# A change to a kernel

A Trainium2 kernel in raw Bass. Each change is traced through the code before it is run; then its result is given, and at the end why.

## The inputs

From the reference program:

~~~python
kernel_name = 'mk_xattn_ffn_d1_seqx_r4_3d6867'
~~~

The reference program's inputs, by name, type and shape:

~~~text
x: float32 [8, 512, 256]
ctx_1024: float32 [8, 512, 256]
L0_xattn_w_sim: float32 [768]
L0_xattn_b_sim: float32 [1]
L0_xattn_W_qv: float32 [1024, 256]
L0_xattn_b_qv: float32 [256]
L0_ffn_ln_g: float32 [256]
L0_ffn_ln_b: float32 [256]
L0_ffn_Wq: float32 [256, 1024]
L0_ffn_Wk: float32 [256, 1024]
L0_ffn_Wv: float32 [256, 1024]
L0_ffn_q_scale: float32 [16, 1, 64]
L0_ffn_k_scale: float32 [16, 1, 64]
L0_ffn_Wo: float32 [1024, 256]
L0_ffn_gate_w: float32 [256, 8]
L0_ffn_gate_b: float32 [8]
L0_ffn_w1: float32 [8, 256, 1024]
L0_ffn_b1: float32 [8, 1024]
L0_ffn_w2: float32 [8, 1024, 256]
L0_ffn_b2: float32 [8, 256]
~~~

## The kernel

This version passes the check below. Parts that the changes do not touch are left out, as marked.

~~~python
from contextlib import ExitStack
import concourse.bass as bass
from concourse import mybir
f32 = mybir.dt.float32
f32r = mybir.dt.float32r
bf16 = mybir.dt.bfloat16
ALU = mybir.AluOpType
ACT = mybir.ActivationFunctionType
AX = mybir.AxisListType
P = 128
CHUNKS, ROWS, D = 8, 512, 256
TT = ROWS // P
KT = D // P
HEADS, DH = 16, 64
PAIRS = HEADS // 2
E, FF = 8, 1024
EPS = 1e-5
QK_SCALE = 10.0
# ... lines 19 to 24 stand in the diff
    with ctx:
        rows = ctx.enter_context(nc.sbuf_tensor("param_rows", [N_COLS, P], f32))
        cols_ps = ctx.enter_context(nc.psum_tensor("psum_columns", [P, 512], f32))
        sem = lambda name: ctx.enter_context(nc.semaphore(name))
# ... lines 29 to 31 left out
        block = ctx.enter_context(nc.Block())
        @block.sync
        def _(sp):
            for at, src, n in ((COL_WSIM, w_sim, 6), (COL_G, ln_g, 2), (COL_B, ln_b, 2)):
                sp.dma_start(rows[at:at + n, :], src.rearrange("(r p) -> r p", p=P)).then_inc(rows_loaded, 16)
            for at, src in ((COL_QS, q_scale), (COL_KS, k_scale)):
                sp.dma_start(rows[at:at + PAIRS, :], src.rearrange("(r h) a d -> r (h a d)", h=2)).then_inc(rows_loaded, 16)
            sp.dma_start(rows[COL_B1:N_COLS, :], b1.rearrange("e (f p) -> (e f) p", p=P)).then_inc(rows_loaded, 16)
        @block.gpsimd
        def _(pool):
            nc.gpsimd.memset(ident[:, :], 0.0).then_inc(ident_zero, 1)
            nc.gpsimd.memset(ones[:, :], 1.0).then_inc(consts_done, 1)
            nc.gpsimd.memset(neg_half[:, :], -0.5).then_inc(consts_done, 1)
            nc.gpsimd.memset(T["mask"][:, :], 0.0).then_inc(ident_zero, 1)
            pool.wait_ge(ident_zero, 2)
            nc.gpsimd.affine_select(out=T["mask"][:, :], in_=T["mask"][:, :], compare_op=ALU.is_ge, fill=MASKED,
                                    base=0, pattern=[[-1, P]], channel_multiplier=1).then_inc(ident_done, 1)
            nc.gpsimd.affine_select(out=ident[:, :], in_=ident[:, :], compare_op=ALU.not_equal, fill=1.0,
                                    base=0, pattern=[[-1, P]], channel_multiplier=1).then_inc(ident_done, 1)
        @block.scalar
        def _(act):
            act.dma_start(T["gate_w"][:, :, :], gate_w.rearrange("(k p) e -> p k e", p=P)).then_inc(gate_loaded, 16)
            act.dma_start(T["gate_b"][:, :], gate_b.unsqueeze(0)).then_inc(gate_loaded, 16)
            act.wait_ge(gate_loaded, 32)
        @block.tensor
        def _(pe):
            pe.wait_ge(rows_loaded, 96)
            pe.wait_ge(ident_done, 2)
            nc.tensor.transpose(cols_ps[:, 0:N_COLS], rows[:, :], ident[0:N_COLS, 0:N_COLS]).then_inc(cols_ready, 1)
        @block.vector
        def _(dve):
            dve.wait_ge(cols_ready, 1)
            nc.vector.tensor_copy(columns[:, :], cols_ps[:, 0:N_COLS]).then_inc(cols_done, 1)
            dve.wait_ge(cols_done, 1)
            nc.vector.scalar_tensor_tensor(out=T["qk_scale"][:, :], in0=columns[:, COL_QS:COL_QS + PAIRS],
                                           scalar=QK_SCALE, in1=columns[:, COL_KS:COL_KS + PAIRS],
                                           op0=ALU.mult, op1=ALU.mult).then_inc(cols_done, 1)
            dve.wait_ge(ident_done, 2)
            nc.vector.tensor_copy(T["ident_b"][:, :], ident[:, :]).then_inc(cols_done, 1)
            dve.wait_ge(consts_done, 2)
def cross_attention_phase(nc, T, x, context, W_qv, b_qv, b_sim, Wq, Wk, Wv, Wo, x1_dram):
    ident, ones, neg_half, columns = T["ident"], T["ones"], T["neg_half"], T["columns"]
    hT_all, self_raw = T["hT_all"], T["self_raw"]
    ctx = ExitStack()
    with ctx:
        sb = lambda name, shape, dt=f32: ctx.enter_context(nc.sbuf_tensor(name, shape, dt))
        pair = lambda name, shape: (sb(name + "_hi", shape, f32r), sb(name + "_lo", shape, f32r))
        sem = lambda name: ctx.enter_context(nc.semaphore(name))
# ... lines 80 to 129 left out
        cx_loaded, w_loaded, qkv_loaded = sem("cx_loaded"), sem("wqv_loaded"), sem("qkv_loaded")
# ... lines 131 to 146 left out
            sem, ("hc_ready", "binv_done", "hc_done", "wmix_done", "wmix_hi", "wmix_split"))
        x1_ready, x1_done, x1_stats, x1_mv, x1_var, x1_rstd, h_done, hT_ready, hT_done, x1_stored = map(
            sem, ("x1_ready", "x1_done", "x1_stats", "x1_mv", "x1_var", "x1_rstd", "h_done", "hT_ready", "hT_done", "x1_stored"))
# ... lines 150 to 156 stand in the diff
            step(CHUNKS - 2, CHUNKS - 1, None, 0)
            step(CHUNKS - 1, None, None, 1)
        @block.sync
        def _(sp):
            def load(q):
                sp.wait_ge(enc_done, q)
                sp.wait_ge(xb_done, q)
                sp.dma_start(xr[:, :, :], x[bass.ds(q, 1), :, :].rearrange("c (t p) d -> p (c t) d", p=P)).then_inc(x_loaded, 16)
# ... lines 165 to 171 stand in the diff
            def prepare(q):
                pool.wait_ge(enc_var, q + 1)
                nc.gpsimd.tensor_tensor(rstd[:, :], veps[:, :], neg_half[:, 0:TT], ALU.pow).then_inc(enc_rstd, 1)
            def with_bias(q, odd, first):
                pool.wait_ge(x_loaded, q * 16 + 16)
                if not first:
                    pool.wait_ge(x1_done, q * 4 - 4)
                nc.gpsimd.tensor_tensor(xb[odd][:, :, :], xr[:, :, :],
                                        bqv_rows[:, :].unsqueeze(1).to_broadcast([P, TT, D]), ALU.add).then_inc(xb_done, 1)
            def step(m, n, q, odd):
                if n is not None:
                    pool.wait_ge(cx_hi, n + 1)
                    nc.gpsimd.tensor_tensor(cx_s[1][:, :, :], cx[:, :, :], cx_s[0][:, :, :].bitcast(f32),
                                            ALU.subtract).then_inc(cx_split, 1)
                if m is not None:
                    for k in range(KT):
                        pool.wait_ge(prod_hi, m * 2 + (k + 1))
                        nc.gpsimd.tensor_tensor(prod_s[1][:, k, :], prod[:, k, :], prod_s[0][:, k, :].bitcast(f32),
                                                ALU.subtract).then_inc(prod_split, 1)
                if q is not None:
                    prepare(q)
                if m is not None:
                    pool.wait_ge(x1_var, m + 1)
                    nc.gpsimd.tensor_tensor(rstd1[:, :], veps1[:, :], neg_half[:, 0:TT], ALU.pow).then_inc(x1_rstd, 1)
                    pool.dma_start(x1_dram[bass.ds(m, 1), :, :, :].rearrange("c t p d -> p (c t) d"),
                                   x1[:, :, :]).then_inc(x1_stored, 16)
                if q is not None:
                    with_bias(q, odd, m is None)
            prepare(0)
            pool.wait_ge(bias_loaded, 32)
            with_bias(0, 0, True)
            steps(nc.gpsimd, step)
            pool.wait_ge(x1_stored, 16 * CHUNKS)
        @block.scalar
        def _(act):
# ... lines 207 to 217 left out
            def step(m, n, q, odd):
# ... lines 219 to 271 left out
        def _(dve):
# ... lines 273 to 300 left out
            def step(m, n, q, odd):
# ... lines 302 to 377 left out
                if n is not None:
# ... lines 379 to 390 left out
                    for t in range(TT):
                        dve.wait_ge(pT_hi, n * 4 + (t + 1))
                        here = slice(t * P, (t + 1) * P)
# ... lines 394 to 413 left out
        def _(pe):
# ... lines 415 to 424 left out
            def features(m, t, odd):
                pe.wait_ge(x1_done, m * 4 + max(t - 1, 0))
                here = slice(t * P, (t + 1) * P)
# ... lines 428 to 432 left out
            def step(m, n, q, odd):
# ... lines 434 to 445 left out
                if m is not None:
# ... lines 447 to 449 left out
                    for k in range(KT):
                        cols = slice(k * P, (k + 1) * P)
                        products(HQ[:, k, :], range(TT), lambda a, j: cx_s[a][:, j, cols],
                                 lambda b, j: probT_s[b][:, j, :]).then_inc(hq_ready, 1)
                if n is not None:
# ... lines 455 to 457 left out
                    for t in range(TT):
# ... lines 459 to 462 left out
                        here = slice(t * P, (t + 1) * P)
# ... lines 464 to 481 left out
                if n is not None:
                    pe.wait_ge(mcol_done, n + 1)
                    nc.tensor.transpose(BATT[0:1, 8:8 + P], mcol[:, :], ident[:, :]).then_inc(mcolT_ready, 1)
# ... lines 485 to 507 left out
                if m is not None:
                    pe.wait_ge(h_done, m + 1)
                    pe.wait_ge(pT_split, m * 4 + 8 if n is not None else m * 4 + 4)
# ... lines 511 to 517 stand in the diff
    PC = 2 * DH
    U = 2 * TT
    BLOCKS = 13
    CU, CO, CT = PAIRS * U, PAIRS * 2, PAIRS * TT
    order = [(hh, t) for hh in range(2) for t in reversed(range(TT))]
    ctx = ExitStack()
    with ctx:
        sb = lambda name, shape, dt=f32: ctx.enter_context(nc.sbuf_tensor(name, shape, dt))
        split = lambda name, shape: (sb(name + "_hi", shape, f32r), sb(name + "_lo", shape, f32r))
        sem = lambda name: ctx.enter_context(nc.semaphore(name))
        with nc.sbuf_tensor("spare", [P, PAIRS, ROWS], f32) as spare:
# ... lines 529 to 534 stand in the diff
        qT_s = [split(f"qT_s{i}", [P, ROWS]) for i in range(2)]
        kT_s = [split(f"kT_s{i}", [P, ROWS]) for i in range(2)]
# ... lines 537 to 539 left out
        prob = sb("prob_b", [P, 2, ROWS])
        probT_s = [split(f"pT_s{i}", [P, BLOCKS, P]) for i in range(2)]
        scaled = sb("scaled", [P, ROWS])
# ... lines 543 to 548 left out
        g_exp = sb("g_exp", [P, TT, E])
        A = ctx.enter_context(nc.psum_tensor("psum_project", [P, 3, 512], f32))
# ... lines 551 to 556 stand in the diff
            sem, ("proj_ready", "qk_copied", "v_hi", "v_split", "sq_done", "ssq_sum", "ssq_done", "norm_pow", "k_done"))
        (qT_ready, qT_hi, qT_split, kT_ready, kT_hi, kT_split) = map(
# ... lines 559 to 561 left out
        (rinv_done, rinv_wide, rinv_kept, o_ready, o_scaled, o_hi, o_split, wo_ready, wo_copied) = map(
            sem, ("brinv_done", "rinv_wide", "rinv_kept", "o_ready", "o_scaled", "o_hi", "o_split", "wo_ready", "wo_copied"))
# ... lines 564 to 568 left out
        block = ctx.enter_context(nc.Block())
        def pairs(engine, begin, pair, finish, after):
            def chunk(c, more):
                g0 = c * PAIRS if isinstance(c, int) else engine.snap(c * PAIRS)
                pair(c, g0, 0, 0, True, False, True, True)
                with engine.Fori(0, 2) as i:
                    for step in (1, 2):
                        p = engine.snap(i * 2 + step)
                        pair(c, engine.snap(g0 + p), p, step % 2, False, False, True, True)
                for p in range(5, PAIRS):
                    fresh = p == PAIRS - 1
                    pair(c, plus(engine, g0, p), p, p % 2, False, fresh, more or not fresh, p < PAIRS - 2)
                finish(c, more)
            begin()
            chunk(0, True)
            with engine.Fori(1, CHUNKS - 1) as c:
                chunk(c, True)
            chunk(CHUNKS - 1, False)
            after(CHUNKS - 1)
        def plus(engine, g, n):
            return g + n if isinstance(g, int) else engine.snap(g + n)
# ... lines 590 to 595 stand in the diff
                if t == 0:
                    past(pool, exp_done, g * U - U)
                    past(pool, o_split, heads_split)
                pool.wait_ge(ssq_done, g * TT + (t + 1))
                nc.gpsimd.tensor_tensor(rnorm[odd][:, t, :, :], ssq[:, t, :, :],
                                        neg_half[:, 0:4].rearrange("p (a h) -> p a h", h=2), ALU.pow).then_inc(norm_pow, 1)
            def v_low(g, odd):
                pool.wait_ge(v_hi, g + 1)
                nc.gpsimd.tensor_tensor(v_s[odd][1][:, :, :], qkv[:, :, 2, :], v_s[odd][0][:, :, :].bitcast(f32),
                                        ALU.subtract).then_inc(v_split, 1)
            def attn_low(g, p, hh):
                pool.wait_ge(o_hi, g * 2 + (hh + 1))
                rows = slice(hh * DH, (hh + 1) * DH)
                nc.gpsimd.tensor_tensor(attnT_s[1][rows, bass.ds(p, 1), :], scaled[rows, :].unsqueeze(1),
                                        attnT_s[0][rows, bass.ds(p, 1), :].bitcast(f32), ALU.subtract).then_inc(o_split, 1)
            def begin():
                for t in range(TT):
                    powers(0, t, 0, 0)
                v_low(0, 0)
            def pair(c, g, p, odd, start, fresh, more, ahead):
                nxt = plus(pool, g, 1)
                if fresh:
                    pool.wait_ge(o_split, g * 2 - 1)
                    attn_low(g - 1, p - 1, 1)
                if more:
                    for t in range(TT):
                        powers(nxt, t, 1 - odd, g * 2 if start or fresh else g * 2 - 1)
                    v_low(nxt, 1 - odd)
                    pool.wait_ge(v_split, g + 2)
                if not start and not fresh:
                    attn_low(g - 1, p - 1, 1)
                past(pool, o_split, g * 2)
                attn_low(g, p, 0)
            def finish(c, more):
                pool.wait_ge(o_split, c * CO + CO)
                pool.wait_ge(n_var, c + 1)
                nc.gpsimd.tensor_tensor(rstd[:, :], veps[:, :], neg_half[:, 0:TT], ALU.pow).then_inc(n_rstd, 1)
            pairs(nc.gpsimd, begin, pair, finish, lambda c: None)
        @block.scalar
        def _(act):
            def split_h(c):
                past(act, proj_ready, c * CT)
                nc.scalar.activation(h_s[0][:, :, :], hT_all[:, bass.ds(c, 1), :, :].rearrange("p c k n -> p (c k) n"),
                                     ACT.Copy).then_inc(h_hi, 1)
            def from_projection(g, t):
# ... lines 641 to 644 left out
                act.wait_ge(proj_ready, g * TT + (t + 1))
                nc.scalar.activation(qkv[:, t, :, :], A[:, t % 3, 0:3 * PC].rearrange("p (a n) -> p a n", a=3), ACT.Copy).then_inc(qk_copied, 1)
# ... lines 647 to 649 left out
            def v_high(g, odd):
                past(act, o_ready, g * 2 - 2)
                act.wait_ge(qk_copied, g * TT + TT)
                nc.scalar.activation(v_s[odd][0][:, :, :], qkv[:, :, 2, :], ACT.Copy).then_inc(v_hi, 1)
            def q_high(g, p, odd):
                act.wait_ge(qT_ready, g + 1)
                past(act, s_ready, g * U - U)
                nc.scalar.activation(qT_s[odd][0][:, :], A[:, 1, :], ACT.Copy, scale=qk_scale[:, bass.ds(p, 1)]).then_inc(qT_hi, 1)
            def k_high(g, odd):
                act.wait_ge(kT_ready, g + 1)
                nc.scalar.activation(kT_s[odd][0][:, :], A[:, 2, :], ACT.Copy).then_inc(kT_hi, 1)
            def exponentials(g, u, odd):
                hh, t = order[u]
                past(act, pT_ready, g * U + (u - 1))
                act.wait_ge(nmax_done, g * U + (u + 1))
                n = (t + 1) * P
                nc.scalar.activation(prob[:, u % 2, 0:n], S[:, u % 2, 0:n], ACT.Exp, bias=nrowmax[:, u:u + 1],
                                     scale=rnorm[odd][:, t, 0, hh:hh + 1], accum_out=rowsum[:, u:u + 1]).then_inc(exp_done, 1)
            def probT_high(g, u):
                hh, t = order[u]
                if t == TT - 1:
                    past(act, o_ready, g * 2 + (hh - 1))
                act.wait_ge(pT_ready, g * U + (u + 1))
# ... lines 673 to 679 stand in the diff
            def attn_high(c, g, p, hh):
                past(act, wo_ready, c * TT)
                act.wait_ge(o_scaled, g * 2 + (hh + 1))
                rows = slice(hh * DH, (hh + 1) * DH)
                nc.scalar.activation(attnT_s[0][rows, bass.ds(p, 1), :], scaled[rows, :].unsqueeze(1), ACT.Copy).then_inc(o_hi, 1)
            def output_transposed(c, k):
                act.wait_ge(n_ready, c * KT + (k + 1))
                nc.scalar.activation(hT_now[:, k, :], O[:, :], ACT.Identity, scale=columns[:, COL_G + k:COL_G + k + 1],
# ... lines 688 to 691 left out
            def begin():
                for p in range(PAIRS):
# ... lines 694 to 696 left out
                    ins.then_inc(w_hi, 1)
# ... lines 698 to 703 left out
                nc.scalar.activation(wo_s[0][:, :, :], wo_raw, ACT.Copy).then_inc(wo_hi, 1)
# ... lines 705 to 755 left out
        def _(dve):
# ... lines 757 to 768 left out
            def key_norms(g, t, odd):
                dve.wait_ge(norm_pow, g * TT + (t + 1))
                here = qkv[:, t, 1, :].rearrange("p (h d) -> p h d", d=DH)
# ... lines 772 to 779 left out
            def maximum(g, u, odd):
                hh, t = order[u]
# ... lines 782 to 786 left out
            def probT_low(g, u):
                hh, t = order[u]
# ... lines 789 to 791 left out
            def inverse(g, hh):
                dve.wait_ge(exp_done, g * U + (hh + 1) * TT)
                half = slice(hh * TT, (hh + 1) * TT)
# ... lines 795 to 870 left out
            def finish(c, more):
# ... lines 872 to 889 left out
                for t in range(TT):
                    here = spare[:, 0:2, t * P:(t + 1) * P]
# ... lines 892 to 899 left out
        def _(pe):
# ... lines 901 to 930 left out
            def logits(g, u, odd):
                hh, t = order[u]
# ... lines 933 to 941 left out
                nc.tensor.matmul(S[:, u % 2, t * P:n], ident_b[:, :], mask[:, :], start=False, stop=True,
                                 skip_group_check=True).then_inc(s_ready, 1)
# ... lines 944 to 980 left out
            def gates(c):
                pe.wait_ge(hT_done, c * KT + KT)
                for t in range(TT):
                    here = slice(t * P, (t + 1) * P)
# ... lines 985 to 1038 left out
            def finish(c, more):
# ... lines 1040 to 1047 left out
                pe.wait_ge(o_split, c * CO + (CO - 2))
                pe.wait_ge(rinv_kept, c * CO + CO)
                for t in range(TT):
# ... lines 1051 to 1053 left out
                    for i, (a, b, p) in enumerate(steps):
                        if t == 0 and i == len(steps) - len(THREE):
                            pe.wait_ge(o_split, c * CO + CO)
# ... lines 1057 to 1066 left out
def experts_phase(nc, T, ln_g, ln_b, w1, b2, w2, x1_dram, out):
    hT_all, gate_all, columns = T["hT_all"], T["gate_all"], T["columns"]
    ident, neg_half = T["ident"], T["neg_half"]
    moe_sum = hT_all[:, :, :, :].rearrange("p c k n -> p c (k n)").rearrange("p c (t d) -> p c t d", d=D)
    KT, FT = D // P, FF // P
    LAST = E - 1
    ctx = ExitStack()
# ... lines 1074 to 1092 stand in the diff
        veps = sb("veps2", [P, TT], f32)
        rstd = sb("rstd2", [P, TT], f32)
        H = ctx.enter_context(nc.psum_tensor("psum_hid", [P, 4, 512], f32))
        O = ctx.enter_context(nc.psum_tensor("psum_out", [P, 4, 2, D], f32))
        w_loaded = sem("w_loaded")
        b2_loaded = sem("b2_loaded")
        norm_loaded = sem("norm_loaded")
        w_hi_done = sem("w_hi_done")
# ... lines 1101 to 1106 stand in the diff
        sum_begun = sem("sum_begun")
        hid_ready = sem("hid_ready")
        gelu_done = sem("gelu_done")
# ... lines 1110 to 1112 left out
        sum_done = sem("sum_done")
        x1_loaded = sem("x1_loaded")
        stats_done = sem("stats_done")
# ... lines 1116 to 1121 stand in the diff
        block = ctx.enter_context(nc.Block())
        def experts(engine, run):
            run(0, 0, True, False)
            with engine.Fori(0, (E - 2) // 2) as i:
# ... lines 1126 to 1148 stand in the diff
                    sp.wait_ge(x1_loaded, 16 * c)
                else:
                    sp.wait_ge(w_split, 8 * E)
                sp.dma_start(x1c[:, :, :], x1_dram[c, :, :, :].rearrange("t p d -> p t d")).then_inc(x1_loaded, 16)
                sp.wait_ge(y_done, c + 1)
                sp.dma_start(out[c, :, :].rearrange("(t p) d -> p t d", p=P), moe_sum[:, c, :, :]).then_inc(stored, 16)
            sp.wait_ge(stored, 16 * CHUNKS)
        @block.gpsimd
        def _(pool):
# ... lines 1158 to 1176 stand in the diff
                    if not first or f >= 2:
# ... lines 1178 to 1188 stand in the diff
            def split_weights(e, odd, i):
                cols = bass.ds(i * 512, 512)
                nc.vector.tensor_copy(w_hi[odd][:, cols], w_raw[:, cols]).then_inc(w_hi_done, 1)
# ... lines 1192 to 1210 stand in the diff
                dve.wait_ge(hid_hi_done, base + (f + 1))
                nc.vector.tensor_tensor(hid_lo[:, f % 4, :], hid[:, f % 2, :], hid_hi[:, f % 4, :].bitcast(f32),
                                        ALU.subtract).then_inc(hid_split, 1)
            def slot_free(base, f, begun):
                if begun or f >= 4:
# ... lines 1216 to 1221 stand in the diff
                for t in range(TT):
                    ins = nc.vector.scalar_tensor_tensor(
                        out=moe_sum[:, bass.ds(c, 1), t, :], in0=O[:, bass.ds(half + t // 2, 1), t % 2, :],
# ... lines 1225 to 1231 stand in the diff
                ins.then_inc(stats_done, 1)
                dve.wait_ge(stats_done, c + 1)
                for t in range(TT):
                    ins = nc.vector.bn_aggr(mv[:, t, :], bn[:, t, :])
# ... lines 1236 to 1258 stand in the diff
                        split_hidden(base, f)
                        if f == 1:
# ... lines 1261 to 1282 stand in the diff
                at = k * FF + f * P
                return (w_hi, w_lo)[half][odd][:, at:at + P]
            def weights2(odd, half, f):
                at = W1_COLS + f * D
                return (w_hi, w_lo)[half][odd][:, at:at + D]
            def up(odd, c, f, base):
# ... lines 1289 to 1291 left out
                for i, (a, b, k) in enumerate(steps):
                    ins = nc.tensor.matmul(H[:, f % 4, :], weights1(odd, a, k, f),
                                           (h_hi, h_lo)[b][:, bass.ds(c, 1), k, :],
                                           start=i == 0, stop=i == len(steps) - 1)
                ins.then_inc(hid_ready, 1)
            def down(odd, f, n):
                pe.wait_ge(hid_split, n * FT + (f + 1))
                half = n % 2 * 2
                for t in range(TT):
                    for i, (a, b) in enumerate(((0, 0), (1, 0), (0, 1))):
                        tokens = (hid_hi, hid_lo)[a][:, f % 4, t * P:(t + 1) * P]
                        ins = nc.tensor.matmul(O[:, bass.ds(half + t // 2, 1), t % 2, :], tokens, weights2(odd, b, f),
# ... lines 1304 to 1328 stand in the diff
                    base = pe.snap(n * FT)
                    for f in range(FT):
# ... lines 1331 to 1347 stand in the diff
            experts(nc.tensor, run)
def xattn_ffn_kernel(nc, x, context, w_sim, b_sim, W_qv, b_qv, ln_g, ln_b, Wq, Wk, Wv, q_scale, k_scale, Wo,
                     gate_w, gate_b, w1, b1, w2, b2, out):
    x1_dram = nc.dram_tensor("x1_kept", (CHUNKS, TT, P, D), f32, kind="Internal").ap()
    with ExitStack() as ctx:
        T = {}
        for name, shape, dt in (("hT_all", [P, CHUNKS, KT, ROWS], f32), ("gate_all", [P, CHUNKS, TT, E], f32),
                                ("columns", [P, N_COLS], f32), ("ident", [P, P], f32), ("ident_b", [P, P], bf16),
                                ("mask", [P, P], bf16), ("ones", [P, P], f32), ("neg_half", [P, 8], f32),
                                ("qk_scale", [P, PAIRS], f32), ("gate_w", [P, KT, E], f32), ("gate_b", [1, E], f32)):
            T[name] = ctx.enter_context(nc.sbuf_tensor(name, shape, dt))
        setup_phase(nc, T, w_sim, ln_g, ln_b, q_scale, k_scale, gate_w, gate_b, b1)
# ... lines 1360 to 1366 stand in the diff
        'L0_ffn_gate_w', 'L0_ffn_gate_b', 'L0_ffn_w1', 'L0_ffn_b1', 'L0_ffn_w2', 'L0_ffn_b2']
_OUTS = [((8, 512, 256), 'float32')]
# ... lines 1369 to 1386 left out
~~~

## The check

Each version is built for the chip and then run in the instruction-level simulator with its race detector on. The run must end, and the outputs must be finite and agree with the reference within bounds. A version can fail by a data race, a semaphore race, a deadlock, NaN or inf, wrong values, a read of memory that it has not written, or a refusal by the build. The simulator fills memory that was never written with NaN and refuses most reads of bytes that still belong to an earlier tile.

## Change 1, to the kernel above

~~~diff
--- before.py
+++ after.py
@@ -19,6 +19,11 @@
 MASKED = -1e30
 COL_WSIM, COL_G, COL_B, COL_QS, COL_KS, COL_B1 = 0, 6, 8, 10, 18, 26
 N_COLS = COL_B1 + E * FF // P
+def load_expert(queue, w_raw, w1, w2, e, loaded):
+    queue.dma_start(w_raw[:, 0:KT * FF].rearrange("p (k f) -> p k f", k=KT),
+                    w1[bass.ds(e, 1), :, :].rearrange("e (k p) f -> p (e k) f", p=P)).then_inc(loaded, 16)
+    queue.dma_start(w_raw[:, KT * FF:].rearrange("p (k f) -> p k f", k=FF // P),
+                    w2[bass.ds(e, 1), :, :].rearrange("e (k p) f -> p (e k) f", p=P)).then_inc(loaded, 16)
 def setup_phase(nc, T, w_sim, ln_g, ln_b, q_scale, k_scale, gate_w, gate_b, b1):
     ident, ones, neg_half, columns = T["ident"], T["ones"], T["neg_half"], T["columns"]
     ctx = ExitStack()
@@ -150,7 +155,9 @@
         block = ctx.enter_context(nc.Block())
         def steps(engine, step):
             step(None, 0, 1, 1)
-            with engine.Fori(0, (CHUNKS - 2) // 2) as i:
+            step(0, 1, 2, 0)
+            step(1, 2, 3, 1)
+            with engine.Fori(1, (CHUNKS - 2) // 2) as i:
                 for odd in range(2):
                     m = engine.snap(i * 2 + odd)
                     step(m, m + 1, m + 2, odd)
@@ -165,7 +172,8 @@
                 sp.wait_ge(cxT_ready, q * 2)
                 sp.wait_ge(cx_split, q)
                 sp.dma_start(cx[:, :, :], context[bass.ds(q, 1), :, :].rearrange("c (t p) d -> p (c t) d", p=P)).then_inc(cx_loaded, 16)
-            with sp.Fori(0, CHUNKS) as q:
+            load(0)
+            with sp.Fori(1, CHUNKS) as q:
                 load(q)
         @block.gpsimd
         def _(pool):
@@ -511,7 +519,7 @@
                     for k in range(KT):
                         transposes(k, [h[:, t, k * P:(k + 1) * P] for t in range(TT)]).then_inc(hT_ready, 1)
             steps(nc.tensor, step)
-def self_attention_phase(nc, T):
+def self_attention_phase(nc, T, w1, w2):
     ident, ident_b, mask, ones = T["ident"], T["ident_b"], T["mask"], T["ones"]
     neg_half, columns, qk_scale = T["neg_half"], T["columns"], T["qk_scale"]
     hT_all, gate_all, self_raw = T["hT_all"], T["gate_all"], T["self_raw"]
@@ -529,6 +537,8 @@
             pass
         attnT_s = split("attnT_s", [P, PAIRS, ROWS])
         hT_now = spare[:, 2:2 + KT, :]
+        with nc.sbuf_tensor("w_raw_early", [P, KT * FF + FF // P * D], f32) as w_raw_early:
+            pass
         wqkv_s = split("wqkv_s", [P, KT, PAIRS, 3, PC])
         wo_s = split("wo_s", [P, PAIRS, D])
         h_s = split("hT_s", [P, KT, ROWS])
@@ -551,6 +561,7 @@
         S = ctx.enter_context(nc.psum_tensor("psum_logits", [P, 2, 512], f32))
         PT = ctx.enter_context(nc.psum_tensor("psum_probT", [P, 2, 512], f32))
         O = ctx.enter_context(nc.psum_tensor("psum_attn", [P, 512], f32))
+        expert_loaded = sem("expert_loaded")
         (w_hi, w_split, wo_hi, wo_split, h_hi, h_split) = map(
             sem, ("sw_hi", "sw_split", "wo_hi", "wo_split", "bh_hi", "bh_split"))
         (proj_ready, qk_copied, v_hi, v_split, sq_done, ssq_sum, ssq_done, norm_pow, k_done) = map(
@@ -590,6 +601,11 @@
         def past(engine, semaphore, count):
             if not (isinstance(count, int) and count <= 0):
                 engine.wait_ge(semaphore, count)
+        @block.sync
+        def _(sp):
+            sp.wait_ge(proj_ready, CHUNKS * CT)
+            load_expert(sp, w_raw_early, w1, w2, 0, expert_loaded)
+            sp.wait_ge(expert_loaded, 32)
         @block.gpsimd
         def _(pool):
             def powers(g, t, odd, heads_split):
@@ -673,7 +689,7 @@
                 nc.scalar.activation(probT_s[hh][0][:, t:4 * t + 1:3, :], PT[:, u % 2, 0:(t + 1) * P]
                                      .rearrange("p (j i) -> p j i", i=P), ACT.Copy).then_inc(pT_hi, 1)
             def keep_inverses(g, hh):
-                past(act, o_split, g * 2 + (hh - 1))
+                past(act, o_split, g * 2 + (1 if hh else -1))
                 act.wait_ge(rinv_wide, g * 2 + (hh + 1))
                 rows = slice(hh * DH, (hh + 1) * DH)
                 nc.scalar.activation(scaled[rows, :], A[rows, 0, :], ACT.Copy).then_inc(rinv_kept, 1)
@@ -1074,19 +1090,20 @@
     with ctx:
         sb = lambda name, shape, dt: ctx.enter_context(nc.sbuf_tensor(name, shape, dt))
         sem = lambda name: ctx.enter_context(nc.semaphore(name))
-        h_hi = sb("h2T_hi", [P, CHUNKS, KT, ROWS], f32r)
-        h_lo = sb("h2T_lo", [P, CHUNKS, KT, ROWS], f32r)
         W1_COLS = KT * FF
         W_COLS = W1_COLS + FT * D
         w_hi = [sb(f"w_hi{i}", [P, W_COLS], f32r) for i in range(2)]
+        w_raw = sb("w_raw", [P, W_COLS], f32)
         w_lo = [sb(f"w_lo{i}", [P, W_COLS], f32r) for i in range(2)]
-        w_raw = sb("w_raw", [P, W_COLS], f32)
+        h_hi = sb("h2T_hi", [P, CHUNKS, KT, ROWS], f32r)
+        h_lo = sb("h2T_lo", [P, CHUNKS, KT, ROWS], f32r)
         g_rows, b_rows = sb("g_rows", [P, D], f32), sb("b_rows", [P, D], f32)
         b2_sb = sb("b2_sb", [E, D], f32)
         hid = sb("hid", [P, 2, ROWS], f32)
         hid_hi = sb("hid_hi", [P, 4, ROWS], f32r)
         hid_lo = sb("hid_lo", [P, 4, ROWS], f32r)
-        gT = hid[0:E, :, :]
+        g_now = sb("g_now", [P, TT, E], f32)
+        gT = sb("gT", [E, TT, P], f32)
         x1c = w_raw[:, 0:TT * D].rearrange("p (t d) -> p t d", d=D)
         bn = sb("bn2", [P, TT, 6], f32)
         mv = sb("mv2", [P, TT, 2], f32)
@@ -1101,6 +1118,7 @@
         w_split = sem("w_split")
         h_hi_done = sem("h_hi_done")
         h_split = sem("h_split")
+        g_copied = sem("g_copied")
         gT_ready = sem("gT_ready")
         gT_copied = sem("gT_copied")
         bias_ready = sem("bias_ready")
@@ -1116,6 +1134,7 @@
         mv_done = sem("mv_done")
         var_done = sem("var_done")
         rstd_done = sem("rstd_done")
+        norm_done = sem("norm_done")
         norm_step = sem("norm_step")
         y_done = sem("y_done")
         stored = sem("stored")
@@ -1126,23 +1145,28 @@
                 for step in (1, 2):
                     run(engine.snap(i * 2 + step), step % 2, False, False)
             run(LAST, LAST % 2, False, True)
+        def scale_and_add(engine, ops, c):
+            here = moe_sum[:, c, :, :]
+            engine.wait_ge(norm_done, c + 1)
+            engine.wait_ge(norm_loaded, 32)
+            ops.tensor_tensor(here, here, g_rows[:, :].unsqueeze(1).to_broadcast([P, TT, D]), ALU.mult).then_inc(norm_step, 1)
+            engine.wait_ge(norm_step, 2 * c + 1)
+            ops.tensor_tensor(here, here, b_rows[:, :].unsqueeze(1).to_broadcast([P, TT, D]), ALU.add).then_inc(norm_step, 1)
+            engine.wait_ge(norm_step, 2 * c + 2)
+            engine.wait_ge(x1_loaded, 16 * (c + 1))
+            ops.tensor_tensor(here, here, x1c[:, :, :], ALU.add).then_inc(y_done, 1)
+        def out_half(n):
+            return n % 2 * 2
         def cell(e, c):
             return e * CHUNKS + c
         @block.sync
         def _(sp):
-            def load_weights(e, first):
-                if not first:
-                    sp.wait_ge(w_split, 8 * e)
-                sp.dma_start(w_raw[:, 0:W1_COLS].rearrange("p (k f) -> p k f", k=KT),
-                             w1[bass.ds(e, 1), :, :].rearrange("e (k p) f -> p (e k) f", p=P)).then_inc(w_loaded, 16)
-                sp.dma_start(w_raw[:, W1_COLS:W_COLS].rearrange("p (k f) -> p k f", k=FT),
-                             w2[bass.ds(e, 1), :, :].rearrange("e (k p) f -> p (e k) f", p=P)).then_inc(w_loaded, 16)
-            load_weights(0, True)
             sp.dma_start(b2_sb[:, :], b2).then_inc(b2_loaded, 16)
             sp.dma_start(g_rows[:, :], ln_g.unsqueeze(0).to_broadcast([P, D])).then_inc(norm_loaded, 16)
             sp.dma_start(b_rows[:, :], ln_b.unsqueeze(0).to_broadcast([P, D])).then_inc(norm_loaded, 16)
             with sp.Fori(1, E) as e:
-                load_weights(e, False)
+                sp.wait_ge(w_split, 8 * e)
+                load_expert(sp, w_raw, w1, w2, e, w_loaded)
             for c in range(CHUNKS):
                 if c:
                     sp.wait_ge(y_done, c)
@@ -1158,19 +1182,28 @@
             for c in range(CHUNKS):
                 pool.wait_ge(var_done, c + 1)
                 nc.gpsimd.tensor_tensor(rstd[:, :], veps[:, :], neg_half[:, 0:TT], ALU.pow).then_inc(rstd_done, 1)
+                if c < CHUNKS - 1:
+                    scale_and_add(pool, nc.gpsimd, c)
         @block.scalar
         def _(act):
-            act.wait_ge(w_loaded, 32)
+            def tokens_high(c):
+                nc.scalar.activation(h_hi[:, bass.ds(c, 1), :, :], hT_all[:, bass.ds(c, 1), :, :], ACT.Copy).then_inc(h_hi_done, 1)
+                if not (isinstance(c, int) and c == 0):
+                    act.wait_ge(gT_ready, c)
+                nc.scalar.activation(g_now[:, :, :], gate_all[:, bass.ds(c, 1), :, :].rearrange("p c t e -> p (c t) e"),
+                                     ACT.Copy).then_inc(g_copied, 1)
+            def gates_copied(c):
+                if not (isinstance(c, int) and c == 0):
+                    act.wait_ge(bias_ready, c)
+                act.wait_ge(gT_ready, c + 1)
+                nc.scalar.activation(gT[:, :, :], O[0:E, bass.ds(out_half(c), 1), :, :].rearrange("p o a d -> p (o a d)")
+                                     .rearrange("p (t n) -> p t n", t=TT), ACT.Copy).then_inc(gT_copied, 1)
+            tokens_high(0)
+            gates_copied(0)
             for i in range(8):
                 nc.scalar.activation(w_hi[0][:, i * 512:(i + 1) * 512], w_raw[:, i * 512:(i + 1) * 512],
                                      ACT.Copy).then_inc(w_hi_done, 1)
-            for c in range(CHUNKS):
-                nc.scalar.activation(h_hi[:, c, :, :], hT_all[:, c, :, :], ACT.Copy).then_inc(h_hi_done, 1)
-                act.wait_ge(gT_ready, c + 1)
-                if c >= 2:
-                    act.wait_ge(bias_ready, c - 1)
-                nc.scalar.activation(gT[:, c % 2, :], H[0:E, c % 4, :], ACT.Copy).then_inc(gT_copied, 1)
-            def gelus(e, c, first):
+            def gelus(e, c, first, ahead=False):
                 base = act.snap(cell(e, c) * FT)
                 for f in range(FT):
                     act.wait_ge(hid_ready, base + (f + 1))
@@ -1178,11 +1211,19 @@
                         act.wait_ge(hid_split, base + (f - 1))
                     nc.scalar.activation(hid[:, f % 2, :], H[:, f % 4, :], ACT.Gelu_apprx_tanh,
                                          bias=columns[:, bass.ds(e * FT + (COL_B1 + f), 1)]).then_inc(gelu_done, 1)
+                    if ahead and f == 0:
+                        tokens_high(act.snap(c + 1))
+                    if ahead and f == 3:
+                        gates_copied(act.snap(c + 1))
             def run(e, odd, first, last):
                 if first:
-                    gelus(0, 0, True)
-                with nc.scalar.Fori(int(first), CHUNKS) as c:
-                    gelus(e, c, False)
+                    gelus(0, 0, True, True)
+                    with nc.scalar.Fori(1, CHUNKS - 1) as c:
+                        gelus(e, c, False, True)
+                    gelus(e, CHUNKS - 1, False)
+                else:
+                    with nc.scalar.Fori(0, CHUNKS) as c:
+                        gelus(e, c, False)
             experts(nc.scalar, run)
         @block.vector
         def _(dve):
@@ -1192,19 +1233,22 @@
                 dve.wait_ge(w_hi_done, e * 8 + i + 1)
                 nc.vector.tensor_tensor(w_lo[odd][:, cols], w_raw[:, cols], w_hi[odd][:, cols].bitcast(f32),
                                         ALU.subtract).then_inc(w_split, 1)
+            def tokens_low(c):
+                dve.wait_ge(h_hi_done, c + 1)
+                nc.vector.tensor_tensor(h_lo[:, bass.ds(c, 1), :, :], hT_all[:, bass.ds(c, 1), :, :],
+                                        h_hi[:, bass.ds(c, 1), :, :].bitcast(f32), ALU.subtract).then_inc(h_split, 1)
+            def begin_sum(c):
+                dve.wait_ge(h_split, c + 1)
+                dve.wait_ge(bias_ready, c + 1)
+                nc.vector.tensor_copy(moe_sum[:, bass.ds(c, 1), :, :].rearrange("p c (a t) d -> p (c a) t d", a=2),
+                                      O[:, bass.ds(out_half(c), 2), :, :]).then_inc(sum_begun, 1)
+            tokens_low(0)
+            begin_sum(0)
             for i in range(8):
                 dve.wait_ge(w_hi_done, i + 1)
                 cols = slice(i * 512, (i + 1) * 512)
                 nc.vector.tensor_tensor(w_lo[0][:, cols], w_raw[:, cols], w_hi[0][:, cols].bitcast(f32),
                                         ALU.subtract).then_inc(w_split, 1)
-            for c in range(CHUNKS):
-                dve.wait_ge(h_hi_done, c + 1)
-                nc.vector.tensor_tensor(h_lo[:, c, :, :], hT_all[:, c, :, :], h_hi[:, c, :, :].bitcast(f32),
-                                        ALU.subtract).then_inc(h_split, 1)
-                dve.wait_ge(bias_ready, c + 1)
-                dve.wait_ge(h_split, c + 1)
-                nc.vector.tensor_copy(moe_sum[:, c, :, :], O[:, c % 2 * 2:c % 2 * 2 + 2, :, :]
-                                      .rearrange("p a b d -> p (a b) d")).then_inc(sum_begun, 1)
             def split_hidden(base, f):
                 dve.wait_ge(gelu_done, base + (f + 1))
                 nc.vector.tensor_copy(hid_hi[:, f % 4, :], hid[:, f % 2, :]).then_inc(hid_hi_done, 1)
@@ -1216,6 +1260,8 @@
                     dve.wait_ge(out_used, base + (f - 3))
             def add_chunk(e, c, n, first):
                 dve.wait_ge(out_used, (n + 1) * FT)
+                if first:
+                    dve.wait_ge(sum_begun, n + 1)
                 if not first:
                     dve.wait_ge(sum_done, n - (CHUNKS - 1))
                 half = n % 2 * 2
@@ -1225,7 +1271,7 @@
                         scalar=gate_all[:, bass.ds(c, 1), t, bass.ds(e, 1)].rearrange("p a b -> p (a b)"),
                         in1=moe_sum[:, bass.ds(c, 1), t, :], op0=ALU.mult, op1=ALU.add)
                 ins.then_inc(sum_done, 1)
-            def final_norm(c):
+            def final_stats(c):
                 dve.wait_ge(sum_done, cell(LAST, c) + 1)
                 for t in range(TT):
                     ins = nc.vector.bn_stats(bn[:, t, :], moe_sum[:, c, t, :])
@@ -1236,23 +1282,14 @@
                 ins.then_inc(mv_done, 1)
                 dve.wait_ge(mv_done, c + 1)
                 nc.vector.tensor_scalar_add(veps[:, :], mv[:, :, 1], EPS).then_inc(var_done, 1)
+            def final_norm(c):
                 dve.wait_ge(rstd_done, c + 1)
                 for t in range(TT):
                     ins = nc.vector.tensor_scalar(moe_sum[:, c, t, :], moe_sum[:, c, t, :], mv[:, t, 0:1], rstd[:, t:t + 1],
                                                   ALU.subtract, ALU.mult)
-                ins.then_inc(norm_step, 1)
-                dve.wait_ge(norm_step, 3 * c + 1)
-                dve.wait_ge(norm_loaded, 32)
-                nc.vector.tensor_tensor(moe_sum[:, c, :, :], moe_sum[:, c, :, :], g_rows[:, :].unsqueeze(1).to_broadcast([P, TT, D]),
-                                        ALU.mult).then_inc(norm_step, 1)
-                dve.wait_ge(norm_step, 3 * c + 2)
-                nc.vector.tensor_tensor(moe_sum[:, c, :, :], moe_sum[:, c, :, :], b_rows[:, :].unsqueeze(1).to_broadcast([P, TT, D]),
-                                        ALU.add).then_inc(norm_step, 1)
-                dve.wait_ge(norm_step, 3 * c + 3)
-                dve.wait_ge(x1_loaded, 16 * (c + 1))
-                nc.vector.tensor_tensor(moe_sum[:, c, :, :], moe_sum[:, c, :, :], x1c[:, :, :], ALU.add).then_inc(y_done, 1)
+                ins.then_inc(norm_done, 1)
             def run(e, odd, first, last):
-                def chunk(c):
+                def chunk(c, ahead):
                     base = dve.snap(cell(e, c) * FT)
                     for f in range(FT):
                         slot_free(base, f, True)
@@ -1261,22 +1298,36 @@
                             add_chunk(e, c - 1, dve.snap(cell(e, c - 1)), first)
                         if f == 4 and not last:
                             split_weights(e + 1, 1 - odd, c)
-                        if f == 4 and last:
+                        if f == 3 and last:
+                            final_stats(c - 1)
+                        if f == 5 and last:
                             final_norm(c - 1)
+                        if ahead and f == 2:
+                            tokens_low(dve.snap(c + 1))
+                        if ahead and f == 5:
+                            begin_sum(dve.snap(c + 1))
                 for f in range(FT):
                     slot_free(cell(e, 0) * FT, f, not first)
                     split_hidden(cell(e, 0) * FT, f)
+                    if first and f == 2:
+                        tokens_low(1)
+                    if first and f == 5:
+                        begin_sum(1)
                 if last:
                     for c in range(1, CHUNKS):
-                        chunk(c)
+                        chunk(c, False)
                 else:
-                    dve.wait_ge(w_loaded, e * 32 + 64)
+                    dve.wait_ge(w_loaded, e * 32 + 32)
                     split_weights(e + 1, 1 - odd, 0)
-                    with nc.vector.Fori(1, CHUNKS) as c:
-                        chunk(c)
+                    with nc.vector.Fori(1, CHUNKS - first) as c:
+                        chunk(c, first)
+                    if first:
+                        chunk(CHUNKS - 1, False)
                 add_chunk(e, CHUNKS - 1, cell(e, CHUNKS - 1), first)
             experts(nc.vector, run)
+            final_stats(CHUNKS - 1)
             final_norm(CHUNKS - 1)
+            scale_and_add(dve, nc.vector, CHUNKS - 1)
         @block.tensor
         def _(pe):
             def weights1(odd, half, k, f):
@@ -1304,25 +1355,27 @@
                                                start=f == 0 and i == 0 and t % 2 == 0,
                                                stop=f == FT - 1 and i == 2, skip_group_check=True)
                 ins.then_inc(out_used, 1)
+            def gates_transposed(c):
+                if not (isinstance(c, int) and c < 2):
+                    pe.wait_ge(sum_done, c - 1)
+                pe.wait_ge(g_copied, c + 1)
+                for t in range(TT):
+                    ins = nc.tensor.transpose(O[0:E, bass.ds(out_half(c), 1), t // 2, t % 2 * P:(t % 2 + 1) * P], g_now[:, t, :], ident[:, :])
+                ins.then_inc(gT_ready, 1)
+            def biases(c):
+                pe.wait_ge(gT_copied, c + 1)
+                for t in range(TT):
+                    ins = nc.tensor.matmul(O[:, bass.ds(out_half(c) + t // 2, 1), t % 2, :], gT[:, t, :], b2_sb[:, :],
+                                           start=t % 2 == 0, stop=True, skip_group_check=True)
+                ins.then_inc(bias_ready, 1)
+            gates_transposed(0)
             pe.wait_ge(b2_loaded, 16)
-            for c in range(CHUNKS):
-                if c >= 4:
-                    pe.wait_ge(gT_copied, c - 3)
-                for t in range(TT):
-                    ins = nc.tensor.transpose(H[0:E, c % 4, t * P:(t + 1) * P], gate_all[:, c, t, :], ident[:, :])
-                ins.then_inc(gT_ready, 1)
-                pe.wait_ge(gT_copied, c + 1)
-                if c >= 2:
-                    pe.wait_ge(sum_begun, c - 1)
-                for t in range(TT):
-                    ins = nc.tensor.matmul(O[:, c % 2 * 2 + t // 2, t % 2, :], gT[:, c % 2, t * P:(t + 1) * P],
-                                           b2_sb[:, :], start=t % 2 == 0, stop=True, skip_group_check=True)
-                ins.then_inc(bias_ready, 1)
-            pe.wait_ge(w_split, 8)
-            pe.wait_ge(h_split, 2)
-            pe.wait_ge(sum_begun, CHUNKS)
+            biases(0)
+            pe.wait_ge(w_split, 4)
+            pe.wait_ge(h_split, 1)
             up(0, 0, 0, None)
             up(0, 0, 1, None)
+            pe.wait_ge(w_split, 8)
             def run(e, odd, first, last):
                 def chunk(c, closing, begun):
                     n = pe.snap(cell(e, c))
@@ -1331,17 +1384,24 @@
                         if f < FT - 2:
                             up(odd, c, f + 2, base if begun or f + 2 >= 4 else None)
                         elif not closing:
+                            if first and f == FT - 2:
+                                pe.wait_ge(h_split, c + 2)
                             up(odd, c + 1, f + 2 - FT, base + FT)
                         elif not last:
                             if f == FT - 2:
                                 pe.wait_ge(w_split, e * 8 + 16)
                             up(1 - odd, 0, f + 2 - FT, base + FT)
-                        if f == 0 and begun:
+                        if f == 0 and begun and not first:
                             pe.wait_ge(sum_done, n - 1)
+                        if f == 0 and first:
+                            pe.wait_ge(sum_begun, c + 1)
                         down(odd, f, n)
+                        if first and not closing and f == 2:
+                            gates_transposed(pe.snap(c + 1))
+                        if first and not closing and f == 4:
+                            biases(pe.snap(c + 1))
                 if first:
                     chunk(0, False, False)
-                    pe.wait_ge(h_split, CHUNKS)
                 with nc.tensor.Fori(int(first), CHUNKS - 1) as c:
                     chunk(c, False, True)
                 chunk(CHUNKS - 1, True, True)
@@ -1360,7 +1420,7 @@
         with nc.sbuf_tensor("self_raw", [P, 3 * KT + 2, HEADS * DH], f32) as self_raw:
             T["self_raw"] = self_raw
             cross_attention_phase(nc, T, x, context, W_qv, b_qv, b_sim, Wq, Wk, Wv, Wo, x1_dram)
-        self_attention_phase(nc, T)
+        self_attention_phase(nc, T, w1, w2)
         experts_phase(nc, T, ln_g, ln_b, w1, b2, w2, x1_dram, out)
 _INS = ['x', 'ctx_1024', 'L0_xattn_w_sim', 'L0_xattn_b_sim', 'L0_xattn_W_qv', 'L0_xattn_b_qv', 'L0_ffn_ln_g',
         'L0_ffn_ln_b', 'L0_ffn_Wq', 'L0_ffn_Wk', 'L0_ffn_Wv', 'L0_ffn_q_scale', 'L0_ffn_k_scale', 'L0_ffn_Wo',
~~~

### Trace

1. Hunks in order.
- New `load_expert`: two DMAs, w1 into columns 0:2048 and w2 into 2048:4096, 16 each on `loaded`.
- Cross `steps`: `step(0,1,2,0)` and `step(1,2,3,1)` peeled, `Fori` from 1.
- Cross sync: `load(0)` peeled.
- `self_attention_phase` takes w1, w2.
- New freed tensor `w_raw_early` [P, 4096] f32, allocated before `wqkv_s`.
- New semaphore `expert_loaded`.
- New sync block: waits `proj_ready >= CHUNKS*CT`, loads expert 0 into `w_raw_early`, waits 32.
- `keep_inverses`: the `o_split` wait for hh=1 goes from `g*2` to `g*2+1`.
- Experts SBUF order: `w_hi`, `w_raw`, `w_lo`, `h_hi`, `h_lo`; new `g_now`; `gT` becomes its own tensor.
- New semaphores `g_copied`, `norm_done`.
- `scale_and_add`, `out_half`; load of expert 0 into `w_raw` removed.
- Pool runs `scale_and_add` for c < 7.
- ACT: `tokens_high`, `gates_copied` interleaved into expert 0; `act.wait_ge(w_loaded, 32)` removed.
- DVE: `tokens_low`, `begin_sum`, a `sum_begun` wait, `final_stats`/`final_norm`, `w_loaded` count `e*32+32`.
- PE: `gates_transposed`, `biases` into `O`; `w_split` waits 4 and 8; `h_split`, `sum_begun` waits per chunk.

2. Cross loops. The peeled trips give m=0 odd 0 and m=1 odd 1, as i=0 did; i=1,2 give m=2..5; the tail covers 6 and 7. The counts are unchanged, and `load(0)` waits on zeros.

3. Who writes expert 0 before `w_raw` is read? Only the DMA into `w_raw_early`; ACT reads `w_raw[:, i*512:...]` with no wait. The two must share an address. Both phases start allocating after `T` (`self_raw` is freed before `self_attention_phase`). Self phase: `spare` is 8×512×4 = 16 KiB and is freed at its `pass`; `attnT_s` hi and lo take 32 KiB; `w_raw_early` lands at 32 to 48 KiB. Experts phase: `w_hi[0]`, `w_hi[1]` are 16 KiB each; `w_raw` lands at 32 to 48 KiB. The offsets agree under stack-like reuse. The suspicion of a refused read under another name stays partly open: the Trainium skill does not say how raw tensors of different names are tracked, and the allocator is not printed. `sp.wait_ge(expert_loaded, 32)` holds the block open until the bytes land.

4. What does the early DMA overwrite? `wqkv_s` hi is 2×8×3×128×4 = 24 KiB from offset 32 KiB, so `w_raw_early` lies wholly in it. CT = 32, so the wait is `proj_ready >= 256`, the last projection tile (g=63, t=3: `g*TT + t+1` = 256). The Trainium skill, TensorE: Matmul & The Clock Gate, states that matmuls end in program order, so all projection reads are complete. The projection lines themselves are left out.

5. `keep_inverses`, hh=1, waits `o_split >= 2g+1`, given by `attn_low(g, p, 0)`, which needs `o_hi >= 2g+1` from ACT's `attn_high(.., 0)`. A cycle arises if ACT issues that after `keep_inverses(g,1)`; ACT's `pair` is left out. No verdict rests here.

6. Space. T is about 35 KiB; experts: 32+16+32+64 weights and tokens, 2+1 rows, 20 hidden, 2 for `gT`: about 205 KiB, up by `gT` 2048 B and `g_now` 128 B. In bytes: T = 32768+1024+360+512+256+256+512+32+32+64+32 = 35848; experts = 147456+2048+1024+20480+128+2048+96+32+16+16 = 173344; total 209192. The Trainium skill, SBUF — State Buffer, gives about 208 KiB (212992 B) usable. It fits with about 3,600 B for padding.

7. `O` banks in expert 0. Chunk c uses banks `c%2*2` and the next. `gates_transposed(c+1)` writes bank `out_half(c+1)`, last read by `add_chunk(c-1)`, which brings `sum_done` to c. The wait is `(c+1)-1` = c. For c=0 the argument `pe.snap(1)` gives at most a wait on 0. Trip c=6: writes bank 2, waits 6, given by cell 5. `biases` waits `gT_copied`, so ACT's read of the bank is done; the other bank is covered by the same `sum_done` wait earlier on PE. `begin_sum(c+1)` waits `bias_ready >= c+2`; `down` f=0 waits `sum_begun >= c+1` before `start=True` overwrites. Meanwhile chunk c accumulates in the opposite pair. In expert 1, `sum_done >= n-1` returns: n=8 waits 7, cell 6, banks 0 and 1. Every reuse has a wait.

8. Accumulation bits. `biases` t=0 starts and clears the bank; t=1 overwrites columns 256:512 where bits are clear, also the columns the transposes wrote, since that start cleared them. `down` starts again on t%2==0. Values hold. Layout: transpose t sits at flat column 128t, matching `(t n)` with n=128.

9. `g_now` and `gT` reuse. `tokens_high(c)` waits `gT_ready >= c` before rewriting `g_now`; `gates_copied(c)` waits `bias_ready >= c` before rewriting `gT`. `moe_sum[c]` aliases `hT_all[c]`; `begin_sum` waits `h_split >= c+1`, which follows `h_hi_done`. The `h_split` wait in `add_chunk` is replaced in effect by `sum_begun >= n+1`.

10. Cycles in chunk c of expert 0. ACT `tokens_high(c+1)` after gelu 0 needs `gT_ready >= c+1`, from the previous chunk. PE after `down(2)` needs `g_copied` and `sum_done >= c` (DVE at f=1). ACT after gelu 3 needs that transpose; `down(2)` needs only gelu 2. PE `biases` after `down(4)` needs ACT's copy, issued before gelu 4. DVE `begin_sum` after split 5 needs `biases`, which needs split 4. `h_split >= c+2` at f=6 comes from DVE f=2. No cycle closes.

11. Weights. `w_split >= 4` covers columns 0:2048, all that `up` reads; 8 precedes `down`. `w_loaded` now counts from expert 1: e=0 waits 32, e=6 waits 224 = 7×32. SP's next load waits `w_split >= 8e`, which implies DVE's wait has passed. `w_hi_done`: 8 from ACT, then e+1=1, i=0 waits 9.

12. Final norm. `norm_step`: pool gives 2 per chunk; c=0 waits 1, 2; c=6 waits 13, 14. DVE runs c=7 with waits 15 and 16. Which increments can meet 15? DVE's mult waits `norm_done >= 8`, its own, and `norm_loaded >= 32`. `final_stats(7)`, `rstd_done >= 8` precedes it, and pool issues `rstd` for c=7 after its own `engine.wait_ge(norm_step, 14)`. So 14 has been reached before DVE increments. The wait is unambiguous.

13. `y_done` now has two incrementers. SP waits 7, then `x1_loaded >= 112`, loads x1 for c=7; DVE's increment needs `x1_loaded >= 128`, after SP saw 7. Ordered.

14. `rstd`, `veps`, `mv`. Pool rewrites `rstd` for c+1 after `var_done >= c+2`, which DVE raises after `final_norm(c)` with waits between. `bn_aggr` rewrites `mv` after `final_norm(c)` read it, same engine, write after read, with `stats_done` waits on later instructions; the old code had an explicit `norm_step` wait after that read, now gone from DVE. DVE's queue is strict FIFO, per the Trainium skill, PSUM — Partial Sum Buffer, and `dve.wait_ge(stats_done, c + 1)` waits on a later DVE instruction's completion. `veps` is rewritten after `rstd_done`. Pool operands are all SBUF.

15. Weighing. No printed line yields a certain fault. The riskiest new access is ACT's read of `w_raw` from bytes written as `w_raw_early`; the offsets match at 32 KiB and `sp.wait_ge(expert_loaded, 32)` orders it. Next are the unseen ACT order of step 5 and register-offset PSUM transposes. A pass is expected.

Verdict before the run: it passes the check (chance of passing: 62 in 100).

### Result

The version read memory that it had not written, or went out of bounds.

~~~text
RuntimeError: Attempt to read data for sbuf tensor w_raw (id: 121) accessed memory that's potentially conflicting with
  - w_raw_early (line 540, 
~~~

## Trying a fix

Step 3 left this open and step 15 ranked it riskiest: the message refuses a read of `w_raw` (id 121) because `w_raw_early`, line 540, owns the bytes. Equal offsets do not carry ownership between names. Expert 0's ACT and DVE reads need the handle its DMA wrote; later loads write `w_raw` themselves.

~~~diff
--- before.py
+++ after.py
@@ -539,5 +539,5 @@
         hT_now = spare[:, 2:2 + KT, :]
         with nc.sbuf_tensor("w_raw_early", [P, KT * FF + FF // P * D], f32) as w_raw_early:
-            pass
+            T["w_raw_early"] = w_raw_early
         wqkv_s = split("wqkv_s", [P, KT, PAIRS, 3, PC])
         wo_s = split("wo_s", [P, PAIRS, D])
@@ -1202,5 +1202,5 @@
             gates_copied(0)
             for i in range(8):
-                nc.scalar.activation(w_hi[0][:, i * 512:(i + 1) * 512], w_raw[:, i * 512:(i + 1) * 512],
+                nc.scalar.activation(w_hi[0][:, i * 512:(i + 1) * 512], T["w_raw_early"][:, i * 512:(i + 1) * 512],
                                      ACT.Copy).then_inc(w_hi_done, 1)
             def gelus(e, c, first, ahead=False):
@@ -1248,5 +1248,5 @@
                 dve.wait_ge(w_hi_done, i + 1)
                 cols = slice(i * 512, (i + 1) * 512)
-                nc.vector.tensor_tensor(w_lo[0][:, cols], w_raw[:, cols], w_hi[0][:, cols].bitcast(f32),
+                nc.vector.tensor_tensor(w_lo[0][:, cols], T["w_raw_early"][:, cols], w_hi[0][:, cols].bitcast(f32),
                                         ALU.subtract).then_inc(w_split, 1)
             def split_hidden(base, f):
~~~

Both consumers of expert 0's raw weights now read through the tensor that the early DMA wrote, as `self_raw` is already used after its own context ends. `w_raw` still reserves the bytes, and every later read of it follows a DMA into it. No count or space total changes. The remaining risk is a race or a wrong wait in the interleaved gates, biases or final norm, which the refused read stopped the run from reaching. Chance of passing: 82 in 100.

The patched version passed the check.

The run confirms that the refused reads were the only fault that the check meets in this version; nothing ran on a chip. By the printed sizes, with freed space reused as on a stack, the renamed reads address the same bytes in the same order, so the patch quiets the check and leaves the program as it was. It gives up no overlap. The forecast's "as `self_raw` is already used" guesses at left-out lines: the printed one only fetches it.

## Why change 1 failed

The rule that decides the case is in the check's description: most reads of bytes that still belong to an earlier tile are refused. The refusal here shows that the completion wait and the shared bytes did not hand them over.

Before the change, `load_weights(0, True)` wrote expert 0 under the readers' own name, and `act.wait_ge(w_loaded, 32)` held ACT until it landed.

If both tensors start 32 KiB past `T`, as the printed sizes give, a chip would likely read the right weights (not run).

The trace in hindsight. Step 3 reached the pair and left the suspicion "partly open". The check's description closes it. The step had already shown that no line writes `w_raw` before ACT reads it, so both outcomes of the address question fail: with overlap the bytes belong to the early tensor, without it they hold no expert weights. Step 15 then took matching offsets and a completion wait as enough; these settle address and order, not ownership. Its sentence "No printed line yields a certain fault" is therefore false: the printed reads of `w_raw` have no earlier write to it.

The space sum in step 6 recounts to 209192, and the patched version leaves it unchanged. Step 9 speaks of an `h_split` wait in `add_chunk` being replaced; the diff shows no such wait there, and the `sum_begun` wait is a plain addition. This slip does not bear on the fault.

To carry over. When a load is moved into an earlier phase under a new tensor name, check that the first readers use that same tensor. A later tensor placed at the same address does not inherit the earlier tensor's writes. Until something is written through the later one, the simulator refuses most reads through it, even with equal offsets and a completed wait.
